# A change to a kernel

A Trainium2 kernel in Tile for eight cores. Each change is traced through the code before it is run; then its result is given, and at the end why.

## The inputs

From the reference program:

~~~python
kernel_name = 'mk_prb_d1_jaxref_r2_013e1a'
_drawn_inputs = setup_float32
def setup_float32(seed: int=0):
    np.random.seed(seed)
    _w = jnp.asarray
    def _L0_attn_setup():
        import jax, jax.numpy as jnp
        import numpy as np
        H = 2048
        D = H // 4
        key = jax.random.key(0)
        k1, k2, k3, k4, k5 = jax.random.split(key, 5)
        x = jax.random.normal(k1, (4, 2048, H), dtype=jnp.float32)
        s_in = 1.0 / np.sqrt(H)
        Wqkv = jax.random.normal(k2, (H, 3 * D), dtype=jnp.float32) * s_in
        bqkv = jax.random.normal(k3, (3 * D,), dtype=jnp.float32) * 0.01
        Wo = jax.random.normal(k4, (D, H), dtype=jnp.float32) * (1.0 / np.sqrt(D))
        bo = jax.random.normal(k5, (H,), dtype=jnp.float32) * 0.01
        return {'x': x, 'Wqkv': Wqkv, 'bqkv': bqkv, 'Wo': Wo, 'bo': bo}
    _L0_attn_in = _L0_attn_setup()
    def _L0_ffn_setup():
        import jax, jax.numpy as jnp
        import numpy as np
        IN_F = 2048
        OUT_F = 2048
        RANK = 8
        NUM_EXPERTS = 64
        TOP_K = 16
        ROUTER_DIM = 16
        ALPHA = 32
        SCALING = ALPHA / TOP_K
        BOTTLENECK = NUM_EXPERTS * RANK
        key = jax.random.key(0)
        ks = jax.random.split(key, 5)
        x = jax.random.normal(ks[0], (4, 2048, IN_F), dtype=jnp.float32)
        bound_a = float(np.sqrt(6.0 / IN_F))
        A_w = jax.random.uniform(ks[1], (BOTTLENECK, IN_F), jnp.float32, -bound_a, bound_a)
        B_w = jax.random.normal(ks[2], (OUT_F, BOTTLENECK), dtype=jnp.float32) * 0.02
        Wq_w = jax.random.normal(ks[3], (ROUTER_DIM, IN_F), dtype=jnp.float32) * 0.02
        keys = jax.random.normal(ks[4], (NUM_EXPERTS, ROUTER_DIM), dtype=jnp.float32) * 0.01
        return {'x': x, 'A_w': A_w, 'B_w': B_w, 'Wq_w': Wq_w, 'keys': keys}
    _L0_ffn_in = _L0_ffn_setup()
    _d = {'L0_attn_x': _L0_attn_in['x'], 'L0_attn_Wqkv': _L0_attn_in['Wqkv'], 'L0_attn_bqkv': _L0_attn_in['bqkv'], 'L0_attn_Wo': _L0_attn_in['Wo'], 'L0_attn_bo': _L0_attn_in['bo'], 'L0_ffn_A_w': _L0_ffn_in['A_w'], 'L0_ffn_B_w': _L0_ffn_in['B_w'], 'L0_ffn_Wq_w': _L0_ffn_in['Wq_w'], 'L0_ffn_keys': _L0_ffn_in['keys']}
    _x0 = _d['L0_attn_x']
    _d['L0_attn_x'] = jax.random.normal(jax.random.fold_in(jax.random.key(0), 1), (2, 2048, 2048), dtype=_x0.dtype)
    del _x0
    return _d
def setup_float32(seed=0):
    import zlib
    import numpy as np
    out = dict(_drawn_inputs(seed))
    spreads = {}
    factors = {'L0_attn_bqkv': 5.802, 'L0_attn_bo': 5.737}
    for name, (base, spread) in spreads.items():
        noise = np.random.default_rng([zlib.crc32(name.encode()), seed]).standard_normal(out[name].shape)
        drawn = base * np.exp(spread * noise) if base else spread * noise
        out[name] = jnp.asarray(drawn.astype(out[name].dtype))
    for name, factor in factors.items():
        out[name] = (out[name] * factor).astype(out[name].dtype)
    return out
def setup_inputs():
    return {k: jnp.asarray(v).astype(jnp.bfloat16) for k, v in setup_float32(0).items()}
~~~

## The kernel

This version passes the check below.

~~~python
from contextlib import ExitStack
import numpy as np
from concourse import bass, mybir
from concourse.libnrt import (
    PhysicalAddress,
    get_dma_mask_from_physical,
    logical_to_physical_core_id,
)
from concourse.masks import make_identity
BF = mybir.dt.bfloat16
F32 = mybir.dt.float32
ACTF = mybir.ActivationFunctionType
ALU = mybir.AluOpType
AX = mybir.AxisListType
ENG = mybir.EngineType
P = 128
H = 2048
D = 512
TOK = 512
NT = TOK // P
CB = H // P
DB = D // P
NE = 64
RANK = 8
SCALING = 2.0
EPS = 1e-5
def input_shard_spec():
    return {
        "L0_attn_x": ("core_a", ("core_b", "hbm"), None),
        "L0_ffn_A_w": (None, ("core_a", "core_b", "hbm")),
        "L0_ffn_B_w": (("core_a", "core_b", "hbm"), None),
    }
def _chip_cores(arm):
    me = arm.logical % 8
    base = arm.logical - me
    phys = [
        logical_to_physical_core_id(base + r, arm.node_id_4 & 1, trn_type="TRN2")
        for r in range(8)
    ]
    return me, phys
def _split_mask(mask, n):
    engines = [e for e in range(16) if mask >> e & 1]
    cuts = [len(engines) * i // n for i in range(n + 1)]
    return [sum(1 << e for e in engines[a:b]) for a, b in zip(cuts, cuts[1:])]
def kernel(tc, ins, outs):
    nc = tc.nc
    x = ins["L0_attn_x"][:, :, :].rearrange("b (t p) c -> (b t) p c", p=P)
    wqkv = ins["L0_attn_Wqkv"]
    wo = ins["L0_attn_Wo"]
    out = outs[0]
    out_t = out[:, :, :].rearrange("b (s t p) c -> (b s) t p c", s=4, p=P)
    pieces = [(t, c, 2) for t in range(NT - 2) for c in (0, 2)]
    pieces += [(NT - 2, c, 1) for c in range(4)]
    pieces += [(NT - 1, c, n) for c, n in ((0, 0.5), (0.5, 0.5), (1, 1), (2, 1), (3, 1))]
    pieces = [(t, int(c * 512), int(n * 512)) for t, c, n in pieces]
    scale = 1.0 / float(np.sqrt(np.float32(D)))
    with (
        tc.sbuf_pool(name="const", bufs=1) as cp,
        tc.sbuf_pool(name="work", bufs=2) as wp,
        tc.sbuf_pool(name="small", bufs=2) as sp,
        tc.psum_pool(name="ps", bufs=1) as pp,
    ):
        def acc(name):
            return pp.tile([P, 512], F32, name=name, tag="acc", bufs=6)
        def trp(name):
            return pp.tile([P, 8, P], BF, name=name, tag="tr", bufs=2)
        hot = cp.tile([P, 512], BF, name="hot", tag="row_hot")
        nc.vector.memset(hot[:], 1.0)
        ident = cp.tile([P, P], BF, name="ident")
        make_identity(nc, ident[:])
        eps_t = cp.tile([P, 1], F32, name="eps_t")
        nc.vector.memset(eps_t[:], EPS)
        warm = cp.tile([P, 1], F32, name="warm")
        nc.scalar.activation(warm[:], eps_t[:], ACTF.Sqrt, bias=eps_t[:])
        xt = [cp.tile([P, H], BF, name=f"x{t}") for t in range(NT)]
        w_v = cp.tile([P, CB, D], BF, name="w_v", tag="w_a")
        w_k = cp.tile([P, CB, D], BF, name="w_k", tag="w_b")
        ab_sh = cp.tile([P, 2, 1024], BF, name="ab_sh", tag="p_sb")
        a_sh = ab_sh[:, 0, :].rearrange("p (n c) -> p n c", n=4)
        b_sh = ab_sh[:, 1, :].rearrange("p (o n) -> p o n", o=2)
        bq_row = cp.tile([12, P], BF, name="bq_row")
        keys_sb = cp.tile([NE, 16], BF, name="keys_sb")
        wr_q = cp.tile([16, H], BF, name="wr_q", tag="q_t")
        bo_bc = cp.tile([P, H], BF, name="bo_bc")
        def load_w(dst, f0, c0, c1):
            nc.sync.dma_start(
                out=dst[:, c0:c1, :],
                in_=wqkv[c0 * P : c1 * P, f0 : f0 + D].rearrange("(c p) f -> p c f", p=P),
            )
        def load_x(t, h):
            nc.sync.dma_start(
                out=xt[t][:, h * 1024 : h * 1024 + 1024], in_=x[t][:, h * 1024 : h * 1024 + 1024]
            )
        load_x(0, 0)
        load_x(0, 1)
        nc.sync.dma_start(out=keys_sb[:], in_=ins["L0_ffn_keys"][:, :])
        nc.sync.dma_start(out=wr_q[:], in_=ins["L0_ffn_Wq_w"][:, :])
        load_w(w_v, 2 * D, 0, 4)
        nc.sync.dma_start(out=xt[1][:], in_=x[1])
        load_w(w_v, 2 * D, 4, 8)
        load_w(w_v, 2 * D, 8, 12)
        load_w(w_v, 2 * D, 12, 16)
        nc.sync.dma_start(out=xt[2][:], in_=x[2])
        nc.sync.dma_start(out=xt[3][:], in_=x[3])
        nc.sync.dma_start(out=a_sh, in_=ins["L0_ffn_A_w"][:, :].rearrange("(n p) c -> p n c", p=P))
        nc.sync.dma_start(out=b_sh, in_=ins["L0_ffn_B_w"][:, :].rearrange("(o p) n -> p o n", p=P))
        for c in range(0, CB, 4):
            load_w(w_k, D, c, c + 4)
        nc.sync.dma_start(out=bq_row[:], in_=ins["L0_attn_bqkv"][:].rearrange("(j p) -> j p", p=P))
        nc.sync.dma_start(out=bo_bc[:], in_=ins["L0_attn_bo"][:].partition_broadcast(P))
        k_own = cp.tile([P, DB, TOK], BF, name="k_own")
        v_own = cp.tile([P, NT, D], BF, name="v_own")
        k_rem = cp.tile([P, 3, DB, TOK], BF, name="k_rem")
        v_rem = cp.tile([P, 3, NT, D], BF, name="v_rem")
        at_all = cp.tile([P, 8, 2, 512], BF, name="at_all")
        bt_all = cp.tile([P, 4, 8, 256], BF, name="bt_all")
        ab_own = cp.tile([P, 2, 1024], BF, name="ab_own", tag="ptt")
        at_own = ab_own[:, 0, :].rearrange("p (c n) -> p c n", c=2)
        bt_own = ab_own[:, 1, :].rearrange("p (n o) -> p n o", n=4)
        recv = {}
        def alloc_recv(tiles):
            for i, (t, c, n) in enumerate(pieces):
                if t not in tiles:
                    continue
                if t in (0, NT - 1):
                    recv[i] = rcv_sb[:, c * 7 : (c + n) * 7].rearrange("p (r c) -> p r c", r=7)
                elif t == NT - 2:
                    if c % 1024 == 0:
                        buf = cp.tile([P, CB, 512], BF, name=f"recv_{t}_{c}", tag=("w_a", "xnt")[c // 1024])
                    k = c % 1024 // 512 * 7
                    recv[i] = buf[:, k : k + 7, :]
                else:
                    recv[i] = nc.dram_tensor(f"recv_{t}_{c}", [7, P, n], BF)[:, :, :].rearrange("r p c -> p r c")
        rcv_sb = cp.tile([P, 4 * 7 * 512], BF, name="rcv_sb")
        alloc_recv((0, 1))
        first = ExitStack()
        cc = first.enter_context(
            tc.collective(
                replica_groups=[list(range(8))],
                shared_outs=[at_all[:], bt_all[:], k_rem[:], v_rem[:], *recv.values()],
                sems=6 + len(recv),
            )
        )
        cur = [cc]
        s_at, s_bt, s_v, s_k = cc.sems[0], cc.sems[1], cc.sems[2:4], cc.sems[4:6]
        s_out = dict(zip(recv, cc.sems[6:]))
        xnt = cp.tile([P, CB, TOK], BF, name="xnt", tag="xnt")
        keys_t = cp.tile([16, NE], BF, name="keys_t")
        w_r = cp.tile([P, CB, NE], BF, name="w_r")
        xns, stats, mvs = {}, {}, {}
        wr_ps = [acc("wr_ps") for _ in range(2)]
        def router_weight():
            for cb in range(CB):
                nc.tensor.matmul(
                    wr_ps[cb // 8][:, (cb % 8) * NE : (cb % 8 + 1) * NE],
                    lhsT=wr_q[:, cb * P : (cb + 1) * P], rhs=keys_t[:], start=True, stop=True,
                )
        def router_weight_copy():
            for h in range(2):
                nc.scalar.copy(
                    w_r[:, h * 8 : h * 8 + 8, :], wr_ps[h][:].rearrange("p (c e) -> p c e", e=NE)
                )
        def ln_stats(t, j0, j1):
            if j0 == 0:
                stats[t] = sp.tile([P, 4, 6], F32, name="st")
            for j in range(j0, j1):
                nc.vector.bn_stats(stats[t][:, j, :], xt[t][:, j * 512 : (j + 1) * 512])
        def ln_norm(t):
            mv = sp.tile([P, 2], F32, name="mv")
            nc.vector.bn_aggr(mv[:], stats.pop(t)[:])
            rs = sp.tile([P, 1], F32, name="rs")
            nc.scalar.activation(rs[:], mv[:, 1:2], ACTF.Sqrt, bias=eps_t[:])
            nc.vector.reciprocal(rs[:], rs[:])
            xn = xns[t] = wp.tile([P, H], BF, name="xn", tag="row")
            for h in range(2):
                hs = slice(h * 1024, h * 1024 + 1024)
                nc.vector.tensor_scalar(
                    xn[:, hs], xt[t][:, hs], mv[:, 0:1], rs[:], ALU.subtract, ALU.mult
                )
        def transpose_tile(t):
            xn = xns.pop(t)
            for h in range(2):
                tp = trp("x_tr")
                for c in range(8):
                    cb = h * 8 + c
                    nc.tensor.transpose(tp[:, c, :], xn[:, cb * P : (cb + 1) * P], ident[:])
                dst = xnt[:, h * 8 : h * 8 + 8, t * P : (t + 1) * P]
                if h == 0 and t > 0:
                    nc.vector.tensor_copy(dst, tp[:])
                else:
                    nc.scalar.copy(dst, tp[:])
        v_ps = {}
        def v_part(t, q0, q1):
            if q0 == 0:
                v_ps[t] = acc("v_ps")
            for c in range(4 * q0, 4 * q1):
                nc.tensor.matmul(
                    v_ps[t][:], lhsT=xnt[:, c, t * P : (t + 1) * P], rhs=w_v[:, c, :],
                    start=c == 0, stop=c == CB - 1,
                )
            if q1 == 4:
                nc.scalar.copy(v_own[:, t, :], v_ps[t][:])
        def warm_pe(n):
            ps = acc("warm_ps")
            for _ in range(n):
                nc.tensor.matmul(ps[:], lhsT=hot[:, :P], rhs=hot[:], start=True, stop=True)
        with tc.manual_schedule(engines={ENG.PE, ENG.DVE, ENG.Activation}):
            warm_pe(10)
            tpk = trp("keys_tr")
            nc.tensor.transpose(tpk[:16, 0, :NE], keys_sb[:], ident[:NE, :NE])
            nc.scalar.copy(keys_t[:], tpk[:16, 0, :NE])
            ln_stats(0, 0, 4)
            ln_norm(0)
            warm_pe(1)
            router_weight()
            warm_pe(3)
            transpose_tile(0)
            router_weight_copy()
            ln_stats(1, 0, 4)
            v_part(0, 0, 3)
            ln_norm(1)
            transpose_tile(1)
            v_part(0, 3, 4)
            ln_stats(2, 0, 4)
            ln_norm(2)
            v_part(1, 0, 3)
            transpose_tile(2)
            ln_stats(3, 0, 4)
            ln_norm(3)
            v_part(1, 3, 4)
            v_part(2, 0, 3)
            transpose_tile(3)
            v_part(2, 3, 4)
            v_part(3, 0, 2)
            tp = trp("a_tr")
            for c in range(2):
                for n in range(4):
                    nc.tensor.transpose(tp[:, c * 4 + n, :], a_sh[:, n, c * P : (c + 1) * P], ident[:])
            nc.vector.tensor_copy(at_own, tp[:].rearrange("p (c n) f -> p c (n f)", c=2))
            tp = trp("b_tr")
            for n in range(4):
                for o in range(2):
                    nc.tensor.transpose(tp[:, n * 2 + o, :], b_sh[:, o, n * P : (n + 1) * P], ident[:])
            nc.scalar.copy(bt_own, tp[:].rearrange("p (n o) f -> p n (o f)", n=4))
            v_part(3, 2, 4)
            nc.scalar.activation(warm[:], eps_t[:], ACTF.Exp)
        inc = cc.remote_dma_broadcast_einops(
            at_all[:], at_own, remote_sem=s_at, repeat="R p c n -> S p R c n"
        )
        cc.wait_inc(s_at, inc, acquire=[at_all[:]])
        evac = [0]
        def alt_copy(o, i):
            evac[0] += 1
            if evac[0] % 2:
                nc.vector.tensor_copy(o, i)
            else:
                nc.scalar.copy(o, i)
        def exchange(rem, own, sems):
            for arm in tc.SwitchCoreId([ENG.Pool]):
                me, phys = _chip_cores(arm)
                transfers = []
                for j, mask in zip((1, 2), _split_mask(0xFFFF, 2)):
                    pa = PhysicalAddress.from_phys(phys[me ^ j])
                    transfers.append(
                        bass.RemoteDMATransfer(
                            dma_engine_mask=mask,
                            srcs=[own[:]],
                            dsts=[
                                bass.Dst(rem[:, j - 1], rid=pa.rid, pnc=pa.pnc, write_sem=sems[0].sem)
                            ],
                            alu_op=bass.HOSTGEN_ALU_COPY,
                        )
                    )
                cc.remote_dma_fused(transfers)
            cc.wait_inc(sems[0], 16, acquire=[rem[:, :2]])
            for arm in tc.SwitchCoreId([ENG.Pool]):
                me, phys = _chip_cores(arm)
                pa = PhysicalAddress.from_phys(phys[me ^ 1])
                cc.remote_dma(
                    rem[:, 2], rem[:, 1], remote_sem=sems[1],
                    pid=pa.pnc, routing_id=pa.rid, dma_engine_mask=0xFFFF,
                )
            cc.wait_inc(sems[1], 16, acquire=[rem[:, 2]])
        with tc.manual_schedule(engines={ENG.PE}):
            exchange(v_rem, v_own, s_v)
            w_q = cp.tile([P, CB, D], BF, name="w_q", tag="w_a")
            for c in range(0, CB, 8):
                load_w(w_q, 0, c, c + 8)
            tpb = trp("bias_tr")
            nc.tensor.transpose(tpb[:, 0, :12], bq_row[:], ident[:12, :12])
            b_col = cp.tile([P, 12], F32, name="b_col")
            nc.vector.tensor_copy(b_col[:], tpb[:, 0, :12])
            def proj_t(dst, w, boff):
                for d in range(DB):
                    ps = acc("qk_ps")
                    for c in range(CB):
                        nc.tensor.matmul(
                            ps[:], lhsT=w[:, c, d * P : (d + 1) * P], rhs=xnt[:, c, :],
                            start=c == 0, stop=c == CB - 1,
                        )
                    nc.scalar.activation(
                        dst[:, d, :], ps[:], ACTF.Identity, bias=b_col[:, boff + d : boff + d + 1]
                    )
            proj_t(k_own, w_k, 4)
            w_o = cp.tile([P, DB, H], BF, name="w_o", tag="w_b")
            for h in range(2):
                nc.sync.dma_start(
                    out=w_o[:, 2 * h : 2 * h + 2, :],
                    in_=wo[2 * h * P : (2 * h + 2) * P, :].rearrange("(d p) c -> p d c", p=P),
                )
            exchange(k_rem, k_own, s_k)
            inc = cc.remote_dma_broadcast_einops(
                bt_all[:], bt_own, remote_sem=s_bt, repeat="R p n o -> S p n R o"
            )
            cc.wait_inc(s_bt, inc, acquire=[bt_all[:]])
            q_t = cp.tile([P, DB, TOK], BF, name="q_t", tag="q_t")
            proj_t(q_t, w_q, 0)
            zg_t = cp.tile([P, 4, TOK], BF, name="zg_t")
            zgs = {}
            gates = {}
            def router(t):
                sc = acc("sc_ps")
                for c in range(CB):
                    nc.tensor.matmul(
                        sc[:, :NE], lhsT=xnt[:, c, t * P : (t + 1) * P], rhs=w_r[:, c, :],
                        start=c == 0, stop=c == CB - 1,
                    )
                s0 = sp.tile([P, NE], F32, name="s0")
                nc.vector.tensor_copy(s0[:], sc[:, :NE])
                m8 = sp.tile([P, 8], F32, name="m8")
                nc.vector.max(m8[:], s0[:])
                s1 = sp.tile([P, NE], F32, name="s1")
                nc.vector.match_replace(s1[:], m8[:], s0[:], -1e30)
                m8b = sp.tile([P, 8], F32, name="m8b")
                nc.vector.max(m8b[:], s1[:])
                s2 = sp.tile([P, NE], F32, name="s2")
                nc.vector.match_replace(s2[:], m8b[:], s1[:], -1e30)
                nm = sp.tile([P, 1], F32, name="nm")
                nc.vector.tensor_scalar(nm[:], m8[:, 0:1], -1.0, None, ALU.mult)
                sel = sp.tile([P, NE], F32, name="sel")
                nc.vector.tensor_tensor(sel[:], s0[:], s2[:], ALU.not_equal)
                e = sp.tile([P, NE], F32, name="e")
                nc.scalar.activation(e[:], s0[:], ACTF.Exp, bias=nm[:])
                nc.vector.tensor_tensor(e[:], e[:], sel[:], ALU.mult)
                sm = sp.tile([P, 1], F32, name="sm")
                nc.vector.reduce_sum(sm[:], e[:], axis=AX.X)
                nc.vector.reciprocal(sm[:], sm[:])
                gate = gates[t] = sp.tile([P, NE], F32, name="gate")
                nc.vector.tensor_scalar(gate[:], e[:], sm[:], SCALING, ALU.mult, ALU.mult)
            def z_tile(t):
                zp = acc("z_ps")
                for c in range(CB):
                    nc.tensor.matmul(
                        zp[:], lhsT=xnt[:, c, t * P : (t + 1) * P], rhs=at_all[:, c // 2, c % 2, :],
                        start=c == 0, stop=c == CB - 1,
                    )
                zg = zgs[t] = wp.tile([P, 512], BF, name="zg")
                gate = gates.pop(t)
                nc.vector.tensor_tensor(
                    zg[:].rearrange("p (e r) -> p e r", r=RANK),
                    zp[:].rearrange("p (e r) -> p e r", r=RANK),
                    gate[:].unsqueeze(2).to_broadcast([P, NE, RANK]),
                    ALU.mult,
                )
            def ffn_transpose(t):
                zg = zgs.pop(t)
                tp = trp("z_tr")
                for n in range(4):
                    nc.tensor.transpose(tp[:, n, :], zg[:, n * P : (n + 1) * P], ident[:])
                alt_copy(zg_t[:, :, t * P : (t + 1) * P], tp[:, :4, :])
            def k_slot(j):
                return k_own[:] if j == 0 else k_rem[:, j - 1]
            def v_slot(j):
                return v_own[:] if j == 0 else v_rem[:, j - 1]
            p_tiles, pt_tiles, a_tiles, o_tiles = {}, {}, {}, {}
            def scores(t):
                m4 = sp.tile([P, 4], F32, name="m4")
                pss = []
                for j in range(4):
                    ps = acc("s_ps")
                    for d in range(DB):
                        nc.tensor.matmul(
                            ps[:], lhsT=q_t[:, d, t * P : (t + 1) * P], rhs=k_slot(j)[:, d, :],
                            start=d == 0, stop=d == DB - 1,
                        )
                    nc.vector.reduce_max(m4[:, j : j + 1], ps[:], axis=AX.X)
                    pss.append(ps)
                nm = sp.tile([P, 1], F32, name="nmax")
                nc.vector.reduce_max(nm[:], m4[:], axis=AX.X)
                nc.vector.tensor_scalar(nm[:], nm[:], -scale, None, ALU.mult)
                pt = cp.tile([P, 4, 512], BF, name="p_sb", tag="p_sb")
                l4 = sp.tile([P, 4], F32, name="l4")
                for j in range(4):
                    nc.scalar.activation(
                        pt[:, j, :], pss[j][:], ACTF.Exp, bias=nm[:], scale=scale,
                        accum_out=l4[:, j : j + 1],
                    )
                rl = sp.tile([P, 1], F32, name="rl")
                nc.vector.reduce_sum(rl[:], l4[:], axis=AX.X)
                nc.vector.reciprocal(rl[:], rl[:])
                for h in range(2):
                    nc.vector.tensor_scalar(
                        pt[:, 2 * h : 2 * h + 2, :], pt[:, 2 * h : 2 * h + 2, :], rl[:], None, ALU.mult
                    )
                p_tiles[t] = pt
            def p_transpose(t):
                pt = p_tiles.pop(t)
                ptt = pt_tiles[t] = cp.tile([P, 16, P], BF, name="ptt", tag="ptt")
                for h in range(2):
                    tp = trp("p_tr")
                    for k in range(8):
                        kb = h * 8 + k
                        nc.tensor.transpose(
                            tp[:, k, :], pt[:, kb // 4, (kb % 4) * P : (kb % 4 + 1) * P], ident[:]
                        )
                    alt_copy(ptt[:, h * 8 : h * 8 + 8, :], tp[:])
            xb_tiles = {}
            def residual(t):
                xbs = xb_tiles[t] = []
                for c in range(4):
                    xb = wp.tile([P, 512], F32, name="xb", bufs=4)
                    cs = slice(c * 512, c * 512 + 512)
                    nc.gpsimd.tensor_tensor(xb[:], xt[t][:, cs], bo_bc[:, cs], ALU.add)
                    xbs.append(xb)
            def pv(t):
                ptt = pt_tiles.pop(t)
                ps = acc("pv_ps")
                for d in range(DB):
                    for kb in range(16):
                        nc.tensor.matmul(
                            ps[:, d * P : (d + 1) * P],
                            lhsT=v_slot(kb // 4)[:, kb % 4, d * P : (d + 1) * P],
                            rhs=ptt[:, kb, :],
                            start=kb == 0, stop=kb == 15,
                        )
                at = wp.tile([P, DB, P], BF, name="attn_t")
                nc.vector.tensor_tensor(
                    at[:], ps[:].rearrange("p (d q) -> p d q", d=DB),
                    b_col[:, 8:12].unsqueeze(2).to_broadcast([P, DB, P]), ALU.add,
                )
                a_tiles[t] = at
                o_tiles[t] = (wp.tile([P, H], BF, name="ob", tag="row"), xb_tiles.pop(t))
            def out_z(t, c0, n):
                ps = acc("o_ps")
                for k in range(4):
                    nc.tensor.matmul(
                        ps[:, :n], lhsT=zg_t[:, k, t * P : (t + 1) * P],
                        rhs=bt_all[:, k].rearrange("p r o -> p (r o)")[:, c0 : c0 + n],
                        start=k == 0, stop=False,
                    )
                return ps
            def out_a(t, c0, n, ps):
                ob, xbs = o_tiles[t]
                cs = slice(c0, c0 + n)
                for d in range(DB):
                    nc.tensor.matmul(
                        ps[:, :n], lhsT=a_tiles[t][:, d, :], rhs=w_o[:, d, cs],
                        start=False, stop=d == DB - 1,
                    )
                xb = xbs[c0 // 512][:, c0 % 512 : c0 % 512 + n]
                nc.vector.tensor_tensor(ob[:, cs], ps[:, :n], xb, ALU.add)
                for i, (pt_, p0, pn) in enumerate(pieces):
                    if pt_ == t and p0 + pn == cs.stop:
                        send_out(i, t, slice(p0, p0 + pn), ob)
            def out_chunk(t, c):
                out_a(t, c * 512, 512, out_z(t, c * 512, 512))
            def send_out(i, t, cols, ob):
                own = nc.scalar if t == NT - 1 else nc.sync
                own.dma_start(out=out_t[0, t][:, cols], in_=ob[:, cols])
                for arm in tc.SwitchCoreId([ENG.Pool, ENG.SP]):
                    me, phys = _chip_cores(arm)
                    masks = [get_dma_mask_from_physical(p, phys[0]) for p in phys]
                    if me == 0:
                        if t >= NT - 2:
                            cur[0].wait_entry_barrier(synchronizes=[])
                        total = sum(m.bit_count() for m in masks[1:])
                        cur[0].wait_inc(s_out[i], total, acquire=[recv[i]])
                        nc.sync.dma_start(
                            out=out_t[1:8, t][:, :, cols].rearrange("r p c -> p r c"),
                            in_=recv[i],
                        )
                    else:
                        pa = PhysicalAddress.from_phys(phys[0])
                        cur[0].remote_dma(
                            recv[i][:, me - 1, :], ob[:, cols], remote_sem=s_out[i],
                            pid=pa.pnc, routing_id=pa.rid, dma_engine_mask=masks[me],
                        )
            router(0)
            router(1)
            scores(0)
            z_tile(0)
            z_tile(1)
            second = ExitStack()
            for t in range(NT):
                last = t == NT - 1
                if last:
                    out_chunk(t - 1, 3)
                    ffn_transpose(t)
                p_transpose(t)
                if 1 <= t < NT - 1:
                    out_chunk(t - 1, 3)
                residual(t)
                if t == NT - 2:
                    first.close()
                    new = set(recv)
                    alloc_recv((NT - 2, NT - 1))
                    new = [i for i in recv if i not in new]
                    cur[0] = second.enter_context(
                        tc.collective(
                            replica_groups=[list(range(8))],
                            shared_outs=[recv[i] for i in new],
                            sems=len(new),
                        )
                    )
                    s_out.update(zip(new, cur[0].sems))
                if last:
                    zps = [out_z(t, 0, 256), out_z(t, 256, 256)]
                else:
                    ffn_transpose(t)
                if t + 2 < NT:
                    router(t + 2)
                    z_tile(t + 2)
                pv(t)
                if last:
                    zps.append(out_z(t, 512, 512))
                    out_a(t, 0, 256, zps[0])
                    out_a(t, 256, 256, zps[1])
                    out_a(t, 512, 512, zps[2])
                    out_chunk(t, 2)
                    out_chunk(t, 3)
                else:
                    scores(t + 1)
                    for c in range(3):
                        out_chunk(t, c)
            second.close()
~~~

## The check

Each version is built for the chip and then run in the instruction-level simulator with its race detector on. The run must end, and the outputs must be finite and agree with the reference within bounds. A version can fail by a data race, a semaphore race, a deadlock, NaN or inf, wrong values, a read of memory that it has not written, or a refusal by the build. The simulator fills memory that was never written with NaN and refuses most reads of bytes that still belong to an earlier tile. Tile gives a tile its slot at its first write; tiles of one tag take their slots in the order in which the code first writes them, while other ready work may be reordered; a deadlock over slots is found when the kernel is built.

## Change 1, to the kernel above

~~~diff
--- before.py
+++ after.py
@@ -87,16 +87,13 @@
                 out=dst[:, c0:c1, :],
                 in_=wqkv[c0 * P : c1 * P, f0 : f0 + D].rearrange("(c p) f -> p c f", p=P),
             )
-        def load_x(t, h):
-            nc.sync.dma_start(
-                out=xt[t][:, h * 1024 : h * 1024 + 1024], in_=x[t][:, h * 1024 : h * 1024 + 1024]
-            )
-        load_x(0, 0)
-        load_x(0, 1)
+        for j in range(4):
+            cs = slice(j * 512, j * 512 + 512)
+            nc.sync.dma_start(out=xt[0][:, cs], in_=x[0][:, cs])
         nc.sync.dma_start(out=keys_sb[:], in_=ins["L0_ffn_keys"][:, :])
         nc.sync.dma_start(out=wr_q[:], in_=ins["L0_ffn_Wq_w"][:, :])
+        nc.sync.dma_start(out=xt[1][:], in_=x[1])
         load_w(w_v, 2 * D, 0, 4)
-        nc.sync.dma_start(out=xt[1][:], in_=x[1])
         load_w(w_v, 2 * D, 4, 8)
         load_w(w_v, 2 * D, 8, 12)
         load_w(w_v, 2 * D, 12, 16)
@@ -117,24 +114,25 @@
         ab_own = cp.tile([P, 2, 1024], BF, name="ab_own", tag="ptt")
         at_own = ab_own[:, 0, :].rearrange("p (c n) -> p c n", c=2)
         bt_own = ab_own[:, 1, :].rearrange("p (n o) -> p n o", n=4)
-        recv = {}
-        def alloc_recv(tiles):
-            for i, (t, c, n) in enumerate(pieces):
-                if t not in tiles:
+        recv, s_out = {}, {}
+        def alloc_recv(t):
+            out = []
+            for i, (pt_, c, n) in enumerate(pieces):
+                if pt_ != t:
                     continue
-                if t in (0, NT - 1):
-                    recv[i] = rcv_sb[:, c * 7 : (c + n) * 7].rearrange("p (r c) -> p r c", r=7)
-                elif t == NT - 2:
+                if t == NT - 2:
                     if c % 1024 == 0:
                         buf = cp.tile([P, CB, 512], BF, name=f"recv_{t}_{c}", tag=("w_a", "xnt")[c // 1024])
                     k = c % 1024 // 512 * 7
                     recv[i] = buf[:, k : k + 7, :]
                 else:
-                    recv[i] = nc.dram_tensor(f"recv_{t}_{c}", [7, P, n], BF)[:, :, :].rearrange("r p c -> p r c")
+                    recv[i] = rcv_sb[:, c * 7 : (c + n) * 7].rearrange("p (r c) -> p r c", r=7)
+                out.append(i)
+            return out
         rcv_sb = cp.tile([P, 4 * 7 * 512], BF, name="rcv_sb")
-        alloc_recv((0, 1))
-        first = ExitStack()
-        cc = first.enter_context(
+        first_out = alloc_recv(0)
+        stack = ExitStack()
+        cc = stack.enter_context(
             tc.collective(
                 replica_groups=[list(range(8))],
                 shared_outs=[at_all[:], bt_all[:], k_rem[:], v_rem[:], *recv.values()],
@@ -143,7 +141,7 @@
         )
         cur = [cc]
         s_at, s_bt, s_v, s_k = cc.sems[0], cc.sems[1], cc.sems[2:4], cc.sems[4:6]
-        s_out = dict(zip(recv, cc.sems[6:]))
+        s_out.update(zip(first_out, cc.sems[6:]))
         xnt = cp.tile([P, CB, TOK], BF, name="xnt", tag="xnt")
         keys_t = cp.tile([16, NE], BF, name="keys_t")
         w_r = cp.tile([P, CB, NE], BF, name="w_r")
@@ -185,7 +183,10 @@
                     cb = h * 8 + c
                     nc.tensor.transpose(tp[:, c, :], xn[:, cb * P : (cb + 1) * P], ident[:])
                 dst = xnt[:, h * 8 : h * 8 + 8, t * P : (t + 1) * P]
-                if h == 0 and t > 0:
+                if t == 0:
+                    nc.vector.tensor_copy(dst[:, :4, :], tp[:, :4, :])
+                    nc.scalar.copy(dst[:, 4:, :], tp[:, 4:, :])
+                elif h == 0:
                     nc.vector.tensor_copy(dst, tp[:])
                 else:
                     nc.scalar.copy(dst, tp[:])
@@ -217,13 +218,15 @@
             transpose_tile(0)
             router_weight_copy()
             ln_stats(1, 0, 4)
-            v_part(0, 0, 3)
+            v_part(0, 0, 2)
             ln_norm(1)
             transpose_tile(1)
-            v_part(0, 3, 4)
+            v_part(0, 2, 3)
+            v_part(1, 0, 2)
             ln_stats(2, 0, 4)
             ln_norm(2)
-            v_part(1, 0, 3)
+            v_part(0, 3, 4)
+            v_part(1, 2, 3)
             transpose_tile(2)
             ln_stats(3, 0, 4)
             ln_norm(3)
@@ -471,7 +474,7 @@
                     me, phys = _chip_cores(arm)
                     masks = [get_dma_mask_from_physical(p, phys[0]) for p in phys]
                     if me == 0:
-                        if t >= NT - 2:
+                        if t >= 1:
                             cur[0].wait_entry_barrier(synchronizes=[])
                         total = sum(m.bit_count() for m in masks[1:])
                         cur[0].wait_inc(s_out[i], total, acquire=[recv[i]])
@@ -490,7 +493,6 @@
             scores(0)
             z_tile(0)
             z_tile(1)
-            second = ExitStack()
             for t in range(NT):
                 last = t == NT - 1
                 if last:
@@ -500,12 +502,10 @@
                 if 1 <= t < NT - 1:
                     out_chunk(t - 1, 3)
                 residual(t)
-                if t == NT - 2:
-                    first.close()
-                    new = set(recv)
-                    alloc_recv((NT - 2, NT - 1))
-                    new = [i for i in recv if i not in new]
-                    cur[0] = second.enter_context(
+                if t >= 1:
+                    stack.close()
+                    new = alloc_recv(t)
+                    cur[0] = stack.enter_context(
                         tc.collective(
                             replica_groups=[list(range(8))],
                             shared_outs=[recv[i] for i in new],
@@ -532,4 +532,4 @@
                     scores(t + 1)
                     for c in range(3):
                         out_chunk(t, c)
-            second.close()
+            stack.close()
~~~

### Trace

1. Hunks in order.
 - Loads: `xt[0]` arrives in four 512-column DMAs; `load_x` goes; `xt[1]` moves ahead of the first `w_v` quarter.
 - `alloc_recv(t)` now handles one tile and returns its piece indices. Tile 1 moves from DRAM tensors to `rcv_sb`; tile 2 keeps tags `w_a` and `xnt`.
 - First collective: `shared_outs` and `sems` cover tile 0 only; `s_out` is filled by update.
 - `transpose_tile(0)`: each `tp` is evacuated half by VectorE, half by ScalarE.
 - `v_part` quarters of tiles 0 and 1 are interleaved.
 - Core 0's entry-barrier wait starts at `t >= 1`.
 - The collective is closed and reopened at t = 1, 2 and 3 instead of once at t = 2; one `stack` replaces `first` and `second`.

2. Loads. `cs` takes 0:512, 512:1024, 1024:1536, 1536:2048, so all 2048 columns of `xt[0]` are written once. `bn_stats` on slice j reads exactly one piece. `load_x` had only the two removed callers. `w_v` still gets 0:4, 4:8, 8:12, 12:16. Nothing is left unwritten.

3. Names in `alloc_recv`. The local `out` hides `outs[0]` only inside the function; `out_t` was formed earlier. `rcv_sb = cp.tile(...)` stands before `first_out = alloc_recv(0)`. `recv, s_out = {}, {}` exists before `s_out.update(...)`. All names are defined at use.

4. Shapes, by hand.
 - t=0: i=0 is (0, 0, 1024), giving `rcv_sb[:, 0:7168]`; i=1 gives 7168:14336. The tile has 4*7*512 = 14336 columns.
 - t=1: i=2 and i=3 get the same two ranges.
 - t=2: i=4..7 with c = 0, 512, 1024, 1536. `buf` is made at c=0 (tag `w_a`) and c=1024 (tag `xnt`), and k is 0 or 7, so at most 14 of 16 rows are used.
 - t=3: starts 0, 256, 512, 1024, 1536, ending at 2048*7 = 14336.
 Each view is [P, 7, n], which matches `recv[i][:, me - 1, :]` for me = 1..7 and the output side `r p c -> p r c`. No SBUF tile is added, so no space sum is needed.

5. Semaphore counts. The first collective has 6 + 2 = 8: indices 0..5 go to `s_at`, `s_bt`, `s_v`, `s_k`, and `cc.sems[6:]` has two for i=0,1. The later ones have 2, 4 and 5, matching `zip(new, cur[0].sems)`. Every `s_out[i]` is set before its `send_out`.

6. Does any send use a closed collective or one not yet opened? At t=1, `out_chunk(t - 1, 3)` sends tile 0's last piece before `stack.close()`; then the new one opens, and `out_chunk(1, 0..2)` follows `scores(2)`. Piece i=2 goes out at stop 1024. At t=2, `out_chunk(1, 3)` sends i=3 before the close. At t=3, the `if last:` block runs `out_chunk(2, 3)`, sending i=7, before the close. Tile 3's sends follow the last opening. `cur[0]` is right for each.
 Uses of `cc` itself (both exchanges and both broadcasts, with their waits) all precede the loop. An `ExitStack` may be entered again after `close()`.

7. Can a peer write tile 1 into `rcv_sb` while core 0 still stores tile 0? Core 0 waits `s_out[0]` and `s_out[1]`, then reads both ranges with `nc.sync.dma_start(... in_=recv[i])`. Those reads precede the second opening in the code, and its `shared_outs=[recv[i] for i in new]` names the same `rcv_sb` bytes, so the opening depends on the reads through the tile. The original has the same bytes pass from tile 0 to tile 3 across one opening. For tile 3, tile 1's reads are traced at t=1 and t=2, before the t=3 opening.

8. Tile 2's buffers. `xnt` is last read by `z_tile(3)` and `router(3)`, traced at t=1 (`t + 2 < NT`). `w_q` is last read by `proj_t(q_t, w_q, 0)`, before the loop. Both tags are free by the t=2 opening; no slot cycle.

9. Can the semaphores of successive collectives mix? Collective three's data buffers differ from collective two's, so memory alone does not order their openings. Core 0 only receives after the first collective, hence the explicit `cur[0].wait_entry_barrier(synchronizes=[])`. With `t >= 1` it covers tiles 1, 2 and 3, exactly the tiles whose collective core 0 enters without sending. The call per piece recurs within one collective, as it did for tile 2's four pieces. How the builder numbers ready counts and frees semaphores at `close()` is not in the printed lines. This remains a residual risk: three back-to-back transitions where one stood.

10. Could the extra barriers deadlock? Core 0's readiness for tile 1 needs tile 0's stores, which need peers' tile 0 sends under the first collective. Peers' tile 1 sends need that readiness. `residual(2)` on Pool may sit behind such a wait, but the wait depends only on earlier tiles. The chain runs forward: no cycle.

11. Split evacuation. `tp` is [P, 8, P] bf16, 2048 bytes: one bank. `nc.vector.tensor_copy(dst[:, :4, :], tp[:, :4, :])` and `nc.scalar.copy(dst[:, 4:, :], tp[:, 4:, :])` read one bank from two engines. The Trainium skill's PSUM page says that even two reads collide on a bank and quadrant, disjoint columns included. Does anything order them? Both are accesses to one tile, and Tile's bank tracker serializes a same-bank pair of two engines within a tensor; the manual schedule fixes order, and Tile still generates the semaphores. The suspicion closes there. The destinations are disjoint, blocks 0..3 and 4..7 of the half, and SBUF bf16 is legal.

12. `v_part` coverage. Tile 0: 0-2, 2-3, 3-4. Tile 1: 0-2, 2-3, then the unchanged `v_part(1, 3, 4)`. Each chunk runs once, with start at c=0 and stop at c=15. Two groups are open together; does the second `start` clear the first's bits? Each `acc` tile is 2 KiB, its own bank. First writes on `acc`: warm(10), warm(1), the two `wr_ps`, warm(3), v0, filling six slots; v1 takes warm(10)'s, which only PE used. Eight banks: 6 + 2.

13. Engine orders. PE's `v_part(1, 0, 2)` follows `transpose_tile(1)`, which fills `xnt` columns 128:256. On ScalarE, `sqrt` for tile 2 now precedes the copy to `v_own[:, 0, :]`; that sqrt needs VectorE's `bn_aggr`, behind VectorE's tile 1 half copy, which needs only earlier PE transposes. VectorE's new tile 0 copies wait on PE transposes of `xns[0]`, written just before. `tr` has two slots: tile 1's first transpose waits for both halves of tile 0's first `tp`, neither of which waits on later PE work. `xn[2]` reuses `xn[0]`'s row after `transpose_tile(0)`. No cycle.

14. Weighing. The same-bank pair closes by Tile's serialization; shapes, slots and arithmetic close by count. The riskiest new access is tile 1's remote write into `rcv_sb`, closed by `shared_outs=[recv[i] for i in new]` behind core 0's tile 0 stores, with the barrier wait at `t >= 1`. A semaphore mix between repeated collectives is the only open possibility. The forecast is a pass.

Verdict before the run: it passes the check (chance of passing: 77 in 100).

### Result

The version failed with a semaphore race.

~~~text
concourse.bass_interp.WorkerRaceCondition: Worker process crashed during simulation: 1 (exit code 1), 3 (exit code 1), 5 (exit code 1), 6 (exit code 1), 7 (exit code 1), 8 (exit code 1)
Worker 1 raised bass_rust.SemaphoreRace: core 5 (I-5759) increments semaphore 255:monotonic_255 from 32 to 34 and is ordered neither after Pool (I-15743)'s wait for it >= 32 nor after core 7 (I-4231) (incremented it to 18), core 6 (I-4231) (incremented it to 20), core 5 (I-4231) (incremented it to 22), core 2 (I-4231) (incremented it to 24), core 4 (I-4231) (incremented it to 26), core 1 (I-4231) (incremented it to 28), core 3 (I-4231) (incremented it to 30), core 0 (I-4231) (incremented it to 32), which that wait counted: on hardware it may land first and be what that wait saw instead.
(The other workers' errors are in this exception's `raised`, and on stderr.)
~~~

## Trying a fix

The message says core 5's I-5759 raises semaphore 255 from 32 to 34 and follows neither the Pool wait for 32 nor the eight I-4231 increments that it counted. Eight cores at 2 each make 16 per opening: 32 completes the opening at t = 1, so 34 is likely core 5's ready for t = 2. Step 9 left this open. Before t = 2, the collective of t = 1 carries only `cur[0].remote_dma` sends to core 0, so core 5 never learns that another core passed 32. `if t >= 1:` set it off; t = 3 repeats it at 48. One repair is to carry news from every core to every core before the next ready. A small broadcast after each opening except the last, into a tile that the next opening names, does so and keeps tile 1 in `rcv_sb`.

~~~diff
--- before.py
+++ after.py
@@ -494,4 +494,5 @@
             z_tile(0)
             z_tile(1)
+            tok = cp.tile([P, 8, 2, 16], BF, name="tok")
             for t in range(NT):
                 last = t == NT - 1
@@ -504,4 +505,5 @@
                 residual(t)
                 if t >= 1:
+                    nc.gpsimd.tensor_copy(tok[:], at_all[:, :, :, :16])
                     stack.close()
                     new = alloc_recv(t)
@@ -509,9 +511,16 @@
                         tc.collective(
                             replica_groups=[list(range(8))],
-                            shared_outs=[recv[i] for i in new],
-                            sems=len(new),
+                            shared_outs=[tok[:], *[recv[i] for i in new]],
+                            sems=len(new) + (not last),
                         )
                     )
                     s_out.update(zip(new, cur[0].sems))
+                    if not last:
+                        s_tok = cur[0].sems[len(new)]
+                        inc = cur[0].remote_dma_broadcast_einops(
+                            tok[:], hot[:, :32].rearrange("p (c n) -> p c n", c=2),
+                            remote_sem=s_tok, repeat="R p c n -> S p R c n",
+                        )
+                        cur[0].wait_inc(s_tok, inc, acquire=[tok[:]])
                 if last:
                     zps = [out_z(t, 0, 256), out_z(t, 256, 256)]
~~~

Each core broadcasts after its own ready wait. The next local write of `tok` waits for all eight broadcasts, and the next opening names `tok`, so its ready follows every counted increment. The copy at t = 1 also ties that opening to `at_all`. `tok` takes 512 bytes per partition, and the semaphore counts become 8, 3, 5 and 4. The risks are the builder's treatment of the small broadcast and a hidden semaphore race between collectives; a pass is somewhat likelier than not. Chance of passing: 66 in 100.

The patched version passed the check.

The semaphore counts given above for the patch end wrongly: tile 3 has five pieces and the last opening adds no `tok` semaphore, so they are 8, 3, 5 and 5. The pass confirms that the added broadcast leaves no reported race and no deadlock; the patched version was not run on a chip. The fault is cured with real order, tile 1 staying in `rcv_sb`. Given up is some overlap: before the openings at t = 2 and t = 3, Pool's copy into `tok` waits for all eight cores' broadcasts. The copy at t = 1, which ties that opening to `at_all`, was not tested alone.

## Why change 1 failed

An increment from another core that a wait for at least a count did not count is safe only when it is ordered after that wait, or after the increments that the wait counted. This is a rule of semaphore waits, and the ready signals of successive collectives fall under it. Before the change there was one reopening: its signal followed the broadcasts and exchanges of the first collective, and no third round came after it.

On a chip only the checker objects, though the message warns of an early landing: core 5's third signal likely follows its own round-two wait, so every core had already announced itself ready.

The trace in hindsight. Step 9 reached the right place and left it open. It noted that memory does not order the openings of collectives two and three, and that core 0 only receives. It then leaned on `cur[0].wait_entry_barrier(synchronizes=[])`, without asking whether this wait also held back the peers' next signals. A wait on core 0 orders core 0's own later work; a peer is held only by something sent after that wait that reaches it. The patched version supplies that with the broadcast into `tok`.

Listing the senders would have shown the gap: under `if me == 0:` there are only `wait_entry_barrier`, `wait_inc` and a local `nc.sync.dma_start`, none of which sends anything to a peer, and `remote_dma` stands in the `else`. Step 9's own remark, "three back-to-back transitions where one stood", was the deciding difference.

Step 10's forward chain rules out a deadlock but says nothing about whose signal a wait may count. Step 14 should not have ranked the data write to `rcv_sb` above the barrier.

To carry over. When a change opens more collectives in sequence whose ready signals raise the same semaphore, check for each pair of neighbours that each peer's next ready signal is ordered after every core's entry-barrier wait, or after the signals which that wait counted. Something sent after every such wait that reaches the peer before it signals again is one way to get this.
